# A change to a kernel

A Trainium2 kernel in raw Bass. Each change is traced through the code before it is run; then its result is given, and at the end why.

## The inputs

From the reference program:

~~~python
kernel_name = 'mk_audio_tower_d1_tok_audfeat512_r4_da5b27'
~~~

The reference program's inputs, by name, type and shape:

~~~text
x: float32 [32, 750, 128]
L0_tok_W: float32 [2048, 128]
L0_tok_b: float32 [128]
L0_tok_gamma: float32 [128]
L0_tok_beta: float32 [128]
L0_attn_gamma: float32 [128]
L0_attn_w_qkv: float32 [128, 1536]
L0_attn_b_qkv: float32 [1536]
L0_attn_w_a: float32 [128, 512]
L0_attn_b_a: float32 [512]
L0_attn_w_out: float32 [512, 128]
L0_attn_b_out: float32 [128]
L0_ffn_router_w: float32 [16, 128]
L0_ffn_router_b: float32 [16]
L0_ffn_w1: float32 [16, 512, 128]
L0_ffn_b1: float32 [16, 512]
L0_ffn_w2: float32 [16, 128, 512]
L0_ffn_b2: float32 [16, 128]
~~~

## The kernel

This version passes the check below. Parts that the changes do not touch are left out, as marked.

~~~python
from contextlib import ExitStack
import concourse.bass as bass
from concourse import mybir
F32 = mybir.dt.float32
F32R = mybir.dt.float32r
U32 = mybir.dt.uint32
I32 = mybir.dt.int32
ALU = mybir.AluOpType
ACT = mybir.ActivationFunctionType
AX_X = mybir.AxisListType.X
BATCH, SEQ, D = 32, 750, 128
TOKEN_SIZE, STRIDE = 16, 8
WIN = (SEQ - TOKEN_SIZE) // STRIDE + 1
CELLS = WIN + TOKEN_SIZE // STRIDE - 1
HALVES = TOKEN_SIZE // STRIDE
HEADS, DH = 8, 64
INNER = HEADS * DH
CHUNKS = INNER // 128
EXPERTS, FF = 16, 512
FFC = FF // 128
TOKENS = BATCH * WIN
GB = 4
GROUPS = BATCH // GB
GT = GB * WIN
BLOCK = 128
CAP = TOKENS + BLOCK
CAP += -CAP % BLOCK
BLOCKS = (2 * TOKENS + EXPERTS * (BLOCK - 1)) // BLOCK
DUMMY = EXPERTS * CAP
ROW = D + 2
NO_ROW = 2 * TOKENS
PACKED = 6
TABLE = BLOCKS + 2 * PACKED
EPS = 1e-5
LOG_CAP = 87.3
SCALE = DH ** -0.5
CONST = {}
CONST_COLS = 0
# ... lines 39 to 43 left out
ROWS = {}
ROWS_COLS = 0
# ... lines 46 to 48 left out
COLS = {}
COLS_COLS = 0
# ... lines 51 to 54 left out
SLOTS = 8
OUT_STEPS = 8
POOL_OUT = (1, 4)
OUT_ORDER = (0, 1, 2, 3, 4, 5, 6, 7)
PARTS = 4
OB = BATCH // OUT_STEPS
X_SPLIT = 2 * GB * CELLS
def at(n, size=1):
    return bass.ds(n, size) if not isinstance(n, int) else slice(n, n + size)
def build(nc, x, tok_w, proj_w, out_w, w1, w2, b2, consts, rows, cols, block_nos, out):
# ... lines 65 to 68 left out
    def sb(name, shape, dt=F32, stack=ctx):
        return stack.enter_context(nc.sbuf_tensor(name, shape, dt))
    def sem(name):
        return ctx.enter_context(nc.semaphore(name))
    with ctx:
# ... lines 74 to 76 left out
        def const_of(name, p=128):
            a, n = CONST[name]
            return const[0:p, a:a + n]
        def row_of(name):
            a, n = ROWS[name]
            return row[:, a:a + n]
        def col_of(name, i=0):
            return col[:, COLS[name][0] + i:COLS[name][0] + i + 1]
# ... lines 85 to 92 left out
        running = sb("running", [WIN, GB + 1, EXPERTS])
        XG = STRIDE * GB * CELLS
# ... lines 95 to 141 left out
        counts = sb("counts", [WIN, 2, GB, EXPERTS], stack=phase_2)
        xm = [sb(f"xm{u}", [WIN, 2, GB, ROW], stack=phase_2) for u in range(2)]
        xmT = sb("xmT", [128, GT], stack=phase_2)
# ... lines 145 to 154 left out
        chosen = sb("chosen", [WIN, 2, GB, EXPERTS], stack=phase_2)
        both = sb("both", [WIN, GB, EXPERTS], stack=phase_2)
        rank = sb("rank", [WIN, GB, EXPERTS], stack=phase_2)
        ranked = sb("ranked", [WIN, GB, EXPERTS], stack=phase_2)
        place = sb("place", [WIN, 2, GB, EXPERTS], stack=phase_2)
        place_8 = sb("place_8", [WIN, 2 * GB, 8], stack=phase_2)
        place_4 = sb("place_4", [WIN, 2 * GB, 4], stack=phase_2)
        place_2 = sb("place_2", [WIN, 2 * GB, 2], stack=phase_2)
        place_f = sb("place_f", [WIN, 2 * GB], stack=phase_2)
        place_u = [sb(f"place_u{u}", [WIN, 2 * GB], U32, phase_2) for u in range(2)]
# ... lines 165 to 194 left out
        bank = [ctx.enter_context(nc.psum_tensor(f"bank{i}", [128, 512], F32)) for i in range(8)]
        sorted_rows = nc.dram_tensor("sorted_rows", (DUMMY + BLOCK, ROW), F32).ap()
        results = nc.dram_tensor("results", (2 * TOKENS, D), F32).ap()
# ... lines 198 to 226 left out
        qT_done = sem("qT_done")
        xmT_done = sem("xmT_done")
        router_ps = sem("router_ps")
        logits_done = sem("logits_done")
        q_done = sem("q_done")
        kb_done = sem("kb_done")
# ... lines 233 to 235 left out
        sim_done = sem("sim_done")
        xm_done = sem("xm_done")
        h2_done = sem("h2_done")
        xmT_ps = sem("xmT_ps")
        both_done = sem("both_done")
        oT_done = sem("oT_done")
        prefix_ps = sem("prefix_ps")
        av_done = sem("av_done")
        xT_ps = sem("xT_ps")
        packed_done = sem("packed_done")
        xT_done = sem("xT_done")
        w1_done = sem("w1_done")
        hidden_ps = sem("hidden_ps")
# ... lines 249 to 259 left out
        clip_done = sem("clip_done")
        scan_done = sem("scan_done")
        cum_done = sem("cum_done")
        inv_done = sem("inv_done")
        neg_b_done = sem("neg_b_done")
        log_start_done = sem("log_start_done")
        counts_done = sem("counts_done")
        shift3_done = sem("shift3_done")
        xm_twice = sem("xm_twice")
        shifted_done = sem("shifted_done")
        exp_done = sem("exp_done")
        pad_done = sem("pad_done")
        running_done = sem("running_done")
# ... lines 273 to 277 left out
        base2_done = sem("base2_done")
        root2_done = sem("root2_done")
        length_done = sem("length_done")
        guarded_done = sem("guarded_done")
        inverse_done = sem("inverse_done")
        scale2_done = sem("scale2_done")
        hb_done = sem("hb_done")
        stat3_done = sem("stat3_done")
        dve_go = sem("dve_go")
        mv3_done = sem("mv3_done")
        var3_done = sem("var3_done")
        top_logit_done = sem("top_logit_done")
        sum_done = sem("sum_done")
# ... lines 291 to 296 left out
        place_done = sem("place_done")
        chosen_done = sem("chosen_done")
        table_step = sem("table_step")
        yg_done = sem("yg_done")
        rstd1_done = sem("rstd1_done")
        scaled_done = sem("scaled_done")
        pool_go = sem("pool_go")
        rank_done = sem("rank_done")
        ranked_done = sem("ranked_done")
        place_8_done = sem("place_8_done")
        place_4_done = sem("place_4_done")
        place_2_done = sem("place_2_done")
        place_f_done = sem("place_f_done")
        placed_done = sem("placed_done")
        rstd3_done = sem("rstd3_done")
        dest_done = sem("dest_done")
        xv_in1 = sem("xv_in1")
        tails_out0 = sem("tails_out0")
        tails_out1 = sem("tails_out1")
        x_in = (x_in0, x_in1)
        part_in = [sem(f"part_in{k}") for k in range(PARTS)]
        tails_out = (tails_out0, tails_out1)
        scattered = (scattered0, scattered1)
        xv_in = (xv_in0, xv_in1)
        xb_in = [sem(f"xb_in{u}") for u in range(SLOTS)]
# ... lines 322 to 324 left out
        ident_w = const[0:WIN, CONST["ident"][0]:CONST["ident"][0] + WIN]
# ... lines 326 to 330 left out
        first_row = const_of("first_row", WIN).rearrange("p (b e) -> p b e", b=GB)
        b_a = col[:, COLS["b_a"][0]:COLS["b_a"][0] + CHUNKS]
        b1_all = col[:, COLS["b1"][0]:COLS["b1"][0] + EXPERTS * FFC]
        router_w = col[:, COLS["router_w"][0]:COLS["router_w"][0] + EXPERTS]
        def w_part(k):
            n = TOKEN_SIZE * D // PARTS
            return slice(k * n, (k + 1) * n)
        def x_part(k):
            n = XG // PARTS
            return slice(k * n, (k + 1) * n)
        def pad_tails(eng, half):
            for e in range(half, EXPERTS, 2):
                start = eng.value_load(tail_at[0:1, e:e + 1], min_val=e * CAP, max_val=e * CAP + TOKENS)
                eng.dma_start(sorted_rows[bass.ds(start, BLOCK), :], pad[:]).then_inc(tails_out[half], 16)
        def load_results(eng, t):
            for k in OUT_ORDER:
                a = t * TOKENS + k * OB * WIN
                y = (y1, y2)[t][k]
                eng.dma_start(y[:], results[a:a + OB * WIN, :].rearrange("(b i) d -> i b d", i=WIN)).then_inc(y_in[k], 16)
        def add_results(eng, k):
            eng.wait_ge(y_in[k], 32)
            h = h_all[:, k * OB * D:(k + 1) * OB * D]
            f1, f2 = (y[k][:].rearrange("p b d -> p (b d)") for y in (y1, y2))
            eng.tensor_tensor(f1, f1, f2, ALU.add).then_inc(summed[k], 1)
            eng.wait_ge(summed[k], 1)
            eng.tensor_tensor(f1, f1, h, ALU.add).then_inc(summed[k], 1)
        def store_out(eng, half):
            for k in OUT_ORDER[half::2]:
                eng.wait_ge(summed[k], 2)
                eng.dma_start(out[k * OB:(k + 1) * OB].rearrange("b i d -> i b d"), y1[k][:]).then_inc(out_done, 16)
        def by_row(a):
            return a.rearrange("p (b d) -> p b d", b=GB)
        def each_row(name):
            return row_of(name).unsqueeze(1).to_broadcast([WIN, GB, D])
        def spread(a):
            return a.unsqueeze(2).to_broadcast([WIN, GB, EXPERTS])
# ... lines 367 to 393 left out
            def steps(j, slot, role, first):
                word = None
                if eng is not nc.gpsimd:
                    word = eng.value_load(packed[0:1, at(j - first)], min_val=0, max_val=EXPERTS ** PACKED - 1)
                def expert(i):
                    return word // EXPERTS ** (i + first) % EXPERTS
                for k in range(2 if role == 0 else 4):
                    step(j + k, (slot + k) % SLOTS, role if role == 2 else j + k, lambda lag: expert(k - lag))
# ... lines 402 to 408 left out
        def has_group(role, lag):
            return 0 <= role - lag < GROUPS
        def has_unit(role, c, lag):
            return 0 <= CHUNKS * role + c - lag < CHUNKS * GROUPS
        def has_block(role, lag):
            return 0 <= role - lag < BLOCKS
# ... lines 415 to 435 left out
            def stage_v(g, u):
                t = at(g * GT, GT)
                sp.dma_start(xv_hi[u][:].bitcast(F32), xsT_hi[:, t].bitcast(F32)).then_inc(xv_in[u], 16)
                sp.dma_start(xv_lo[u][:].bitcast(F32), xsT_lo[:, t].bitcast(F32)).then_inc(xv_in[u], 16)
# ... lines 440 to 462 left out
            def load_block(j, slot):
                start = sp.value_load(blk_row[0:1, at(j)], min_val=0, max_val=DUMMY)
                sp.dma_start(xb[slot][:], sorted_rows[bass.ds(start, BLOCK), :]).then_inc(xb_in[slot], 16)
# ... lines 466 to 481 left out
        def _(pe):
            def split_matmul(dst, w_hi, w_lo, m_hi, m_lo, first, last):
                pe.matmul(dst, w_hi, m_hi, start=first, stop=False)
                pe.matmul(dst, w_hi, m_lo, start=False, stop=False)
                return pe.matmul(dst, w_lo, m_hi, start=False, stop=last)
            def step(g, u, role):
                def windows(t, r, half):
                    return t[:].rearrange("p (r b n) -> p r b n", r=STRIDE, b=GB)[:, r, :, half:half + WIN]
                def main(r0, r1):
                    for r in range(r0, r1):
                        for half in range(HALVES):
                            w = slice((r * HALVES + half) * D, (r * HALVES + half + 1) * D)
                            mm = split_matmul(bank[u][:, 0:GT], tw_hi[:, w], tw_lo[:, w], windows(x_hi[u], r, half),
                                              windows(x_lo[u], r, half), r == 0 and half == 0,
                                              r == STRIDE - 1 and half == HALVES - 1)
                    return mm
# ... lines 498 to 528 left out
            def project(dst, first_col, g):
                w = slice(first_col, first_col + 128)
                t = at(g * GT, GT)
                return split_matmul(dst[:, 0:GT], pw_hi[:, w], pw_lo[:, w], xsT_hi[:, t], xsT_lo[:, t], True, True)
            def project_a(g, c):
                project(bank[0], 3 * INNER + c * 128, g).then_inc(a_done, 1)
            def project_v(u, b):
                t = slice(b * WIN, (b + 1) * WIN)
                w = slice(2 * INNER, 3 * INNER)
                pe.matmul(bank[5][0:WIN, :], xv_hi[u][:, t], pw_hi[:, w], start=True, stop=False)
                pe.matmul(bank[5][0:WIN, :], xv_lo[u][:, t], pw_hi[:, w], start=False, stop=False)
                pe.matmul(bank[5][0:WIN, :], xv_hi[u][:, t], pw_lo[:, w], start=False, stop=True).then_inc(v_done, 1)
            def start():
                pe.wait_ge(xsT_done, 2)
                pe.wait_ge(pw_done, 1)
                project_a(0, 0)
                pe.wait_ge(e_done, 1)
                project_a(0, 1)
                pe.wait_ge(xv_in0, 32)
                project_v(0, 0)
                pe.wait_ge(vT_done, 1)
                project_v(0, 1)
            def unit(g, u, role, c):
                n = g * CHUNKS + c
                if has_unit(role, c, -2):
                    pe.wait_ge(e_done, n + 2)
                    project_a(g if c + 2 < CHUNKS else g + 1, (c + 2) % CHUNKS)
                if c == 3 and has_group(role, 2):
                    pe.wait_ge(qT_done, n if has_unit(role, c, 1) else GROUPS * CHUNKS)
                    pe.wait_ge(xmT_done, g - 1)
                    for b in range(GB):
                        mm = pe.matmul(bank[1][0:WIN, GT + b * EXPERTS:GT + (b + 1) * EXPERTS], xmT[:, b * WIN:(b + 1) * WIN],
                                       router_w, start=True, stop=True)
                    mm.then_inc(router_ps, 1)
                if has_unit(role, c, 0):
                    if has_unit(role, c, 1):
                        pe.wait_ge(qT_done, n)
                    if c == 0 and has_group(role, 3):
                        pe.wait_ge(logits_done, g - 2)
                    project(bank[1], c * 128, g).then_inc(q_done, 1)
                    if has_unit(role, c, 1):
                        pe.wait_ge(kb_done, n)
                    project(bank[4], INNER + c * 128, g).then_inc(k_done, 1)
                if has_unit(role, c, 1):
                    pe.wait_ge(qT_done, n)
                    pe.wait_ge(kT_done, n)
                    if has_unit(role, c, 2):
                        pe.wait_ge(attn_done, n * 2 - 2)
                    for hd in range(2):
                        f = slice(hd * DH, (hd + 1) * DH)
                        for b in range(GB):
                            t = slice(b * WIN, (b + 1) * WIN)
                            mm = pe.matmul(bank[6 + hd][0:WIN, t], kT[(c + 1) % 2][f, t], qT[(c + 1) % 2][f, t],
                                           start=True, stop=True)
                        mm.then_inc(sim_done, 1)
                if c == 2 and has_group(role, 2):
                    pe.wait_ge(xm_done, g - 1)
                    pe.wait_ge(h2_done, g - 1)
                    for b in range(GB):
                        mm = pe.transpose(bank[3][:, b * WIN:(b + 1) * WIN], xm[u][:, 0, b, 0:D], ident_w)
                    mm.then_inc(xmT_ps, 1)
                if has_unit(role, c, -2) and (c + 2) // CHUNKS + role < GROUPS:
                    pe.wait_ge(vT_done, n + 2)
                    w = u if c < 2 else 1 - u
                    if c == 2:
                        pe.wait_ge(xv_in[w], g * 16 + (48 if u else 32))
                    project_v(w, (c + 2) % CHUNKS)
                if c == 1 and has_group(role, 3):
                    pe.wait_ge(both_done, g - 2)
                    pe.wait_ge(oT_done, n - 2 if has_unit(role, c, 3) else GROUPS * CHUNKS)
                    m = both[:].rearrange("p b e -> p (b e)")
                    pe.matmul(bank[2][0:WIN, GT:GT + GB * EXPERTS], const_of("before", WIN), m, start=True, stop=True)
                    pe.matmul(bank[2][0:WIN, GT + GB * EXPERTS:GT + 2 * GB * EXPERTS], const_of("ones", WIN), m, start=True,
                              stop=True).then_inc(prefix_ps, 1)
                if has_unit(role, c, 2):
                    pe.wait_ge(attn_done, n * 2 - 2)
                    if has_unit(role, c, 3):
# ... lines 606 to 609 left out
                    for hd in range(2):
                        h0 = (2 * ((c + 2) % CHUNKS) + hd) * DH
                        for b in range(GB):
                            t = slice(b * WIN, (b + 1) * WIN)
                            mm = pe.matmul(bank[2][hd * DH:(hd + 1) * DH, t], v[w][:, b, h0:h0 + DH],
                                           attnT[c % 2][:, hd, t], start=True, stop=True)
                    mm.then_inc(av_done, 1)
                if c == 2 and has_group(role, 1):
                    pe.wait_ge(oT_done, g * CHUNKS)
                    if has_group(role, 2):
                        pe.wait_ge(xmT_done, g - 1)
                    if role == 1:
                        pe.wait_ge(ow_in, 16)
# ... lines 623 to 628 left out
            def turn_block(j, slot):
                pe.transpose(bank[slot % 2][:, 0:BLOCK], xb[slot][:, 0:D], ident).then_inc(xT_ps, 1)
# ... lines 631 to 660 left out
        def _(act):
            act.preload_act_table_set("gelu_and_others")
            def split_hi(g, u):
                act.activation(x_hi[u][:], x_raw[u][:], ACT.Copy).then_inc(hi_done, 1)
# ... lines 665 to 673 left out
            def step(g, u, role):
# ... lines 675 to 690 left out
                if has_group(role, 3):
                    act.wait_ge(t2_done, g - 2)
                    act.activation(xsT_hi[:, at((g - 3) * GT, GT)], bank[3][:, 0:GT], ACT.Copy).then_inc(xsT_hi_done, 1)
            def exp_minus_a(c, k, reused):
                act.wait_ge(a_done, k + 1)
                if reused:
                    act.wait_ge(log_done, k - 1)
                act.activation(growth[c % 2][:], bank[0][:, 0:GT], ACT.Exp, bias=neg_b_a[:, c:c + 1], scale=-1.0).then_inc(e_done, 1)
            def log(c, k, reused):
                act.wait_ge(clip_done, k + 1)
                if reused:
                    act.wait_ge(scan_done, k)
                act.activation(log_growth[:, :, 1:WIN + 1], growth[c % 2][:].rearrange("p (b i) -> p b i", b=GB),
                               ACT.Ln).then_inc(log_done, 1)
            def cumulate(c, k, reused):
                act.wait_ge(scan_done, k + 1)
                if reused:
                    act.wait_ge(qT_done, k - 1)
                    act.wait_ge(kT_done, k - 1)
                act.activation(a_cum[c % 2][:], log_sum[:, :, 1:WIN + 1], ACT.Exp, scale=-1.0).then_inc(cum_done, 1)
                act.activation(a_inv[c % 2][:], log_sum[:, :, 1:WIN + 1], ACT.Exp).then_inc(inv_done, 1)
            def start():
                act.preload_act_table_set("natural_log_exp_and_others")
                act.wait_ge(main_done, GROUPS)
                act.wait_ge(neg_b_done, 1)
                act.wait_ge(log_start_done, 1)
                exp_minus_a(0, 0, False)
                exp_minus_a(1, 1, False)
                log(0, 0, False)
                cumulate(0, 0, False)
            def unit(g, u, role, c):
                n = g * CHUNKS + c
                if has_unit(role, c, -1):
                    log((c + 1) % CHUNKS, n + 1, True)
                if c == 2 and has_group(role, 3):
                    act.wait_ge(prefix_ps, g - 2)
                    if has_unit(role, c, 3):
                        act.wait_ge(av_done, n - 2)
                    act.activation(counts[:].rearrange("p t b e -> p (t b e)"), bank[2][0:WIN, GT:GT + 2 * GB * EXPERTS],
                                   ACT.Copy).then_inc(counts_done, 1)
                if has_unit(role, c, 3):
                    act.wait_ge(av_done, n - 2)
                    if c == 3 and has_group(role, 1):
                        act.wait_ge(proj_done, g)
                    act.activation(oT[(c + 1) % CHUNKS][:], bank[2][:, 0:GT], ACT.Copy).then_inc(oT_done, 1)
                if has_unit(role, c, -2):
                    exp_minus_a((c + 2) % CHUNKS, n + 2, True)
                if has_unit(role, c, -1):
                    cumulate((c + 1) % CHUNKS, n + 1, has_unit(role, c, 1))
                if has_unit(role, c, 0):
                    act.wait_ge(k_done, n + 1)
                    if has_unit(role, c, 2):
                        act.wait_ge(kT_done, n - 1)
                    act.activation(kb[c % 2][:], bank[4][:, 0:GT], ACT.Identity, bias=col_of("b_k", c)).then_inc(kb_done, 1)
                if c == 1 and has_group(role, 2):
                    act.wait_ge(shift3_done, g - 1)
                    if has_group(role, 3):
                        act.wait_ge(scattered[u], (g - u - 2) * (GB * 16) + 16)
                    for b in range(GB):
                        ins = act.activation(xm[u][:, 0, b, 0:D], h_all[:, at((g - 2) * (GB * D) + b * D, D)], ACT.Identity,
                                             bias=shift3[:, b:b + 1], scale=rstd3[:, b:b + 1])
                    ins.then_inc(xm_done, 1)
                if c == 2 and has_group(role, 2):
                    act.wait_ge(xmT_ps, g - 1)
                    act.activation(xmT[:], bank[3][:, 0:GT], ACT.Copy).then_inc(xmT_done, 1)
                if c == 3 and has_group(role, 2):
                    act.activation(xm[u][:, 1, :, 0:D], xm[u][:, 0, :, 0:D], ACT.Copy).then_inc(xm_twice, 1)
                if c == 3 and has_group(role, 2):
                    act.wait_ge(shifted_done, g - 1)
                    act.activation(expd[:], shifted[:], ACT.Exp).then_inc(exp_done, 1)
            tokenizer_and_attention(act, step, start, unit)
# ... lines 762 to 765 left out
            def block_step(j, slot, role, expert):
                if has_block(role, 0):
                    p = slot % 2
                    e = expert(0)
                    act.wait_ge(hidden_ps, j + 1)
                    for f in range(FFC):
                        ins = act.activation(hT[p][:, f, :], bank[4 + p][:, f * BLOCK:(f + 1) * BLOCK], ACT.Gelu,
                                             bias=b1_all[:, bass.ds(e * FFC + f, 1)])
                    ins.then_inc(hidden_done, 1)
            expert_steps(act, block_step)
            for u in range(SLOTS):
# ... lines 777 to 780 left out
        def _(dve):
# ... lines 782 to 785 left out
            def split_lo(g, u):
                dve.tensor_tensor(x_lo[u][:, X_SPLIT:], x_raw[u][:, X_SPLIT:], x_hi[u][:, X_SPLIT:].bitcast(F32),
                                  ALU.subtract).then_inc(lo_v_done, 1)
# ... lines 789 to 851 left out
            def clip(c, k):
                dve.wait_ge(e_done, k + 1)
                dve.tensor_scalar(growth[c % 2][:], growth[c % 2][:], 1.0, 1e10, ALU.add, ALU.min).then_inc(clip_done, 1)
            def scan(k, reused):
                dve.wait_ge(log_done, k + 1)
                if reused:
                    dve.wait_ge(inv_done, k)
                dve.tensor_tensor_scan(log_sum[:].rearrange("p b i -> p (b i)"), log_growth[:].rearrange("p b i -> p (b i)"),
                                       const_of("log_cap"), 0.0, ALU.add, ALU.min).then_inc(scan_done, 1)
            def store_v(w, b, count):
                dve.wait_ge(v_done, count)
                dve.tensor_tensor(v[w][:, b, :], bank[5][0:WIN, :], row_of("b_v"), ALU.add).then_inc(vT_done, 1)
            def start():
                dve.wait_ge(main_done, GROUPS)
                dve.memset(log_growth[:, :, 0:1], 0.0).then_inc(log_start_done, 1)
                clip(0, 0)
                clip(1, 1)
                scan(0, False)
                store_v(0, 0, 1)
                store_v(0, 1, 2)
            def unit(g, u, role, c):
                n = g * CHUNKS + c
                if has_unit(role, c, -1):
                    scan(n + 1, True)
                if has_unit(role, c, 0):
                    dve.wait_ge(q_done, n + 1)
                    dve.wait_ge(cum_done, n + 1)
                    dve.scalar_tensor_tensor(qT[c % 2][:], bank[1][:, 0:GT], col_of("b_q", c),
                                             a_cum[c % 2][:].rearrange("p b i -> p (b i)"), ALU.add, ALU.mult).then_inc(qT_done, 1)
                if c == 3 and has_group(role, 2):
                    router_logits(g, role)
                if has_unit(role, c, -2):
                    clip((c + 2) % CHUNKS, n + 2)
                def mask(hd):
                    dve.wait_ge(sim_done, n * 2 - 1 + hd)
                    if hd == 0 and has_unit(role, c, 3):
                        dve.wait_ge(av_done, n - 2)
                    dve.tensor_tensor(attnT[(c + 1) % 2][:, hd, :], bank[6 + hd][0:WIN, 0:GT], causal,
                                      ALU.mult).then_inc(attn_done, 1)
                if has_unit(role, c, 1):
                    mask(0)
                if has_unit(role, c, 0):
                    dve.wait_ge(kb_done, n + 1)
                    dve.wait_ge(inv_done, n + 1)
                    dve.scalar_tensor_tensor(kT[c % 2][:], a_inv[c % 2][:].rearrange("p b i -> p (b i)"), 1e8,
                                             kb[c % 2][:], ALU.min, ALU.mult).then_inc(kT_done, 1)
                if has_unit(role, c, 1):
                    mask(1)
                if has_unit(role, c, -2) and (c + 2) // CHUNKS + role < GROUPS:
                    store_v(u if c < 2 else 1 - u, (c + 2) % CHUNKS, n + 3)
                if c == 0 and has_group(role, 3):
                    choose(g, u)
                if c == 0 and has_group(role, 2):
                    statistics_3(g)
                if c == 3 and has_group(role, 1):
                    residual(g)
            def residual(g):
                dve.wait_ge(proj_done, g)
                dve.wait_ge(hb_done, g)
                h = at((g - 1) * (GB * D), GB * D)
                dve.tensor_tensor(h_all[:, h], bank[3][0:WIN, :], h_all[:, h], ALU.add).then_inc(h2_done, 1)
                dve.wait_ge(const_in, 48)
                dve.wait_ge(h2_done, g)
                for b in range(GB):
                    ins = dve.bn_stats(stat3[:, b, :], h_all[:, at((g - 1) * (GB * D) + b * D, D)])
                ins.then_inc(stat3_done, 1)
            def statistics_3(g):
                dve.wait_ge(stat3_done, g - 1)
                dve.sem_inc(dve_go, 1)
                for b in range(GB):
                    ins = dve.bn_aggr(mv3[:, b, :], stat3[:, b, :])
                ins.then_inc(mv3_done, 1)
                dve.wait_ge(mv3_done, g - 1)
                dve.tensor_scalar(neg_mean3[:], mv3[:, :, 0], -1.0, None, ALU.mult)
                dve.tensor_scalar(var3[:], mv3[:, :, 1], EPS, None, ALU.add).then_inc(var3_done, 1)
            def router_logits(g, role):
                dve.wait_ge(router_ps, g - 1)
                if has_group(role, 0):
                    dve.wait_ge(q_done, (g + 1) * CHUNKS)
                dve.tensor_tensor(logits[:].rearrange("p b e -> p (b e)"), bank[1][0:WIN, GT:GT + GB * EXPERTS], row_of("router_b"),
                                  ALU.add).then_inc(logits_done, 1)
                dve.wait_ge(logits_done, g - 1)
                dve.tensor_reduce(top_logit[:], logits[:], AX_X, ALU.max).then_inc(top_logit_done, 1)
                dve.wait_ge(top_logit_done, g - 1)
                dve.tensor_tensor(shifted[:], logits[:], spread(top_logit[:]), ALU.subtract).then_inc(shifted_done, 1)
            def choose(g, u):
                dve.wait_ge(exp_done, g - 2)
                dve.tensor_reduce(exp_sum[:], expd[:], AX_X, ALU.add).then_inc(sum_done, 1)
                dve.wait_ge(sum_done, g - 2)
                dve.reciprocal(exp_rec[:], exp_sum[:]).then_inc(rec_done, 1)
                dve.wait_ge(rec_done, g - 2)
                dve.tensor_tensor(probs[:], expd[:], spread(exp_rec[:]), ALU.mult).then_inc(probs_done, 1)
                dve.wait_ge(const_in, 48)
                dve.wait_ge(probs_done, g - 2)
                for b in range(GB):
                    ins = dve.max(top8[:, b, :], probs[:, b, :])
                ins.then_inc(top8_done, 1)
                dve.wait_ge(const_in, 48)
                dve.wait_ge(top8_done, g - 2)
                for b in range(GB):
                    ins = dve.max_index(top8_at[:, b, :], top8[:, b, :], probs[:, b, :])
                ins.then_inc(top8_at_done, 1)
                dve.tensor_copy(xm[1 - u][:, :, :, D + 1], top8[:, :, 0:2].rearrange("p b t -> p t b")).then_inc(gates_done, 1)
                dve.wait_ge(top8_at_done, g - 2)
                dve.tensor_copy(top8_atf[:], top8_at[:]).then_inc(top8_atf_done, 1)
                dve.wait_ge(top8_atf_done, g - 2)
                dve.wait_ge(place_done, g - 2)
                for t in range(2):
                    ins = dve.tensor_tensor(chosen[:, t], expert_no, spread(top8_atf[:, :, t]), ALU.is_equal)
                ins.then_inc(chosen_done, 1)
                dve.wait_ge(chosen_done, g - 2)
                dve.tensor_tensor(both[:], chosen[:, 0], chosen[:, 1], ALU.add).then_inc(both_done, 1)
# ... lines 964 to 1008 left out
            def prepare(j, p, e):
                dve.tensor_copy(w1_blk[p][:], w1_all[:, bass.ds(e * FF, FF)]).then_inc(w1_done, 1)
                dve.wait_ge(xT_ps, j + 1)
                dve.tensor_copy(xbT[p][:], bank[p][:, 0:BLOCK]).then_inc(xT_done, 1)
            prepare(0, 0, dve.value_load(packed[0:1, 0:1], min_val=0, max_val=EXPERTS ** PACKED - 1) % EXPERTS)
            def block_step(j, slot, role, expert):
                if has_block(role, -1):
                    if has_block(role, 1):
                        dve.wait_ge(hidden_ps, j)
                    prepare(j + 1, (slot + 1) % 2, expert(-1))
                if has_block(role, 1):
                    p, last = (slot + 1) % 2, (slot - 1) % SLOTS
                    e = expert(1)
                    dve.wait_ge(y_ps, j)
                    dve.tensor_tensor(yb[p][:], bank[6 + p][:, 0:D], b2_all[:, bass.ds(e * D, D)], ALU.add).then_inc(yb_done, 1)
                    dve.wait_ge(yb_done, j)
                    dve.tensor_scalar(yg[last][:], yb[p][:], xb[last][:, D + 1:D + 2], None, ALU.mult).then_inc(yg_done, 1)
# ... lines 1026 to 1030 left out
        def _(pool):
            def split_lo(g, u):
                pool.tensor_tensor(x_lo[u][:, 0:X_SPLIT], x_raw[u][:, 0:X_SPLIT], x_hi[u][:, 0:X_SPLIT].bitcast(F32),
                                   ALU.subtract).then_inc(lo_p_done, 1)
# ... lines 1035 to 1041 left out
            def step(g, u, role):
                if has_group(role, 1):
# ... lines 1044 to 1047 left out
                    pool.wait_ge(rstd1_done, g)
                    pool.tensor_tensor(shift1[:], neg_mean1[:], rstd1[:], ALU.mult).then_inc(shift1_done, 1)
                if has_group(role, 2):
                    pool.wait_ge(base2_done, g - 1)
# ... lines 1052 to 1055 left out
                if has_group(role, 1):
                    pool.wait_ge(normed_done, g)
                    pool.tensor_tensor(by_row(scaled[:]), by_row(normed[1 - u][:]), each_row("gamma"), ALU.mult).then_inc(scaled_done, 1)
                    pool.wait_ge(scaled_done, g)
                    pool.tensor_tensor(by_row(h_all[:, at((g - 1) * (GB * D), GB * D)]), by_row(scaled[:]), each_row("beta"), ALU.add).then_inc(h_done, 1)
            def scatter(g, u, batches):
                for b in batches:
                    for t in range(2):
                        pool.indirect_dma_start(sorted_rows, bass.IndirectOffsetOnAxis(ap=place_u[1 - u][:, t * GB + b:t * GB + b + 1], axis=0),
                                                xm[1 - u][:, t, b, :], None).then_inc(scattered[1 - u], 16)
            def start():
                pool.sem_inc(place_done, 1)
            def sort_group(g, u, role):
                pool.wait_ge(counts_done, g - 2)
                pool.wait_ge(running_done, (g - 3) * (GB + 1) + 1)
                pool.sem_inc(pool_go, 1)
                pool.tensor_copy(running[:, 0, :], running[:, GB, :]).then_inc(running_done, 1)
                for b in range(GB):
                    pool.wait_ge(running_done, (g - 3) * (GB + 1) + 2 + b)
                    pool.tensor_tensor(running[:, b + 1, :], counts[:, 1, b, :], running[:, b, :], ALU.add).then_inc(running_done, 1)
                pool.tensor_tensor(rank[:], counts[:, 0], running[:, 0:GB, :], ALU.add).then_inc(rank_done, 1)
                pool.wait_ge(rank_done, g - 2)
                pool.tensor_tensor(ranked[:], rank[:], first_row, ALU.add).then_inc(ranked_done, 1)
                pool.wait_ge(ranked_done, g - 2)
                for t in range(2):
                    ins = pool.tensor_tensor(place[:, t], chosen[:, t], ranked[:], ALU.mult)
                ins.then_inc(place_done, 1)
                pool.wait_ge(place_done, g - 1)
                p = place[:].rearrange("p t b e -> p (t b) e")
                pool.tensor_tensor(place_8[:], p[:, :, 0:8], p[:, :, 8:16], ALU.add).then_inc(place_8_done, 1)
                pool.wait_ge(place_8_done, g - 2)
                pool.tensor_tensor(place_4[:], place_8[:, :, 0:4], place_8[:, :, 4:8], ALU.add).then_inc(place_4_done, 1)
                pool.wait_ge(place_4_done, g - 2)
                pool.tensor_tensor(place_2[:], place_4[:, :, 0:2], place_4[:, :, 2:4], ALU.add).then_inc(place_2_done, 1)
                pool.wait_ge(place_2_done, g - 2)
                pool.tensor_tensor(place_f[:], place_2[:, :, 0], place_2[:, :, 1], ALU.add).then_inc(place_f_done, 1)
                pool.wait_ge(place_f_done, g - 2)
                pool.sem_inc(pool_go, 1)
                pool.tensor_copy(place_u[1 - u][:], place_f[:]).then_inc(placed_done, 1)
            def unit(g, u, role, c):
                if c == 0 and has_group(role, 2):
                    pool.wait_ge(var3_done, g - 1)
                    pool.tensor_tensor(rstd3[:], var3[:], power[:, 0:GB], ALU.pow).then_inc(rstd3_done, 1)
                    pool.wait_ge(rstd3_done, g - 1)
                    pool.tensor_tensor(shift3[:], neg_mean3[:], rstd3[:], ALU.mult).then_inc(shift3_done, 1)
                if c == 0 and has_group(role, 0):
                    h = by_row(h_all[:, at(g * (GB * D), GB * D)])
                    pool.tensor_tensor(h, h, each_row("b_out"), ALU.add).then_inc(hb_done, 1)
                if c == 1 and has_group(role, 2):
                    if has_group(role, 3):
                        pool.wait_ge(scattered[u], (g - u - 2) * (GB * 16) + 16)
                        pool.sem_inc(pool_go, 1)
                    pool.tensor_copy(xm[u][:, :, :, D].bitcast(U32), result_row).then_inc(dest_done, 1)
                    pool.wait_ge(dest_done, g * 2 - 3)
                    pool.tensor_tensor(result_row, result_row, group_tokens, ALU.add).then_inc(dest_done, 1)
                    pool.wait_ge(dest_done, g * 2 - 2)
                if c == 2 and has_group(role, 3):
                    sort_group(g, u, role)
                    pool.wait_ge(placed_done, g - 2)
                    pool.wait_ge(gates_done, g - 2)
                    pool.wait_ge(dest_done, g * 2 - 4)
                    pool.wait_ge(xm_twice, g - 2)
                    pool.sem_inc(pool_go, 1)
                if c >= 2 and has_group(role, 3):
                    scatter(g, u, range(2 * c - 4, 2 * c - 2))
            tokenizer_and_attention(pool, step, start, unit)
            def block_step(j, slot, role, expert):
                if has_block(role, 1):
                    last = (slot - 1) % SLOTS
                    pool.wait_ge(yg_done, j)
                    pool.sem_inc(pool_go, 1)
                    pool.indirect_dma_start(results, bass.IndirectOffsetOnAxis(ap=xb[last][:, D:D + 1].bitcast(U32), axis=0),
                                            yg[last][:], None, bounds_check=NO_ROW - 1, oob_is_err=False).then_inc(y_out[last], 16)
# ... lines 1129 to 1131 left out
def shape_constants(np):
    f = np.float32
    i = np.arange(WIN)
    parts = {
        "ident": np.eye(128),
        "causal": np.tile(np.where(i[None, :] >= i[:, None], SCALE, 0.0), (1, GB)),
        "before": (i[:, None] < i[None, :]).astype(f),
        "ones": np.ones((WIN, WIN)),
        "log_cap": np.tile(np.where(np.arange(WIN + 1) == 0, 0.0, LOG_CAP), (128, GB)),
        "first_row": np.tile(np.arange(EXPERTS) * CAP, (128, GB)),
        "expert": np.tile(np.arange(EXPERTS), (128, GB)),
# ... lines 1143 to 1145 left out
        "power": np.tile(np.repeat([-0.5, 0.5], GB), (128, 1)),
# ... lines 1147 to 1151 left out
def kernel(x, L0_tok_W, L0_tok_b, L0_tok_gamma, L0_tok_beta, L0_attn_gamma, L0_attn_w_qkv, L0_attn_b_qkv, L0_attn_w_a,
# ... lines 1153 to 1156 left out
    def repeated(a, n):
        return np.broadcast_to(np.asarray(a).reshape(1, -1), (n, np.asarray(a).size))
    def columns(a):
        return np.asarray(a).reshape(-1, 128).T
    used = np.asarray(x)[:, :CELLS * STRIDE].reshape(GROUPS, GB, CELLS, STRIDE, D)
    rows = np.zeros((WIN, ROWS_COLS), np.float32)
    for name, a in (("gamma", L0_tok_gamma), ("beta", L0_tok_beta), ("b_out", L0_attn_b_out),
                    ("b_v", np.asarray(L0_attn_b_qkv)[2 * INNER:]), ("router_b", np.tile(L0_ffn_router_b, GB))):
# ... lines 1165 to 1185 left out
    args = [nc.dram_tensor(name, a.shape, mybir.dt.from_np(a.dtype), kind="ExternalInput").ap() for name, a in arrays.items()]
    out = nc.dram_tensor("out_dram", (BATCH, WIN, D), F32, kind="ExternalOutput").ap()
# ... lines 1188 to 1191 left out
~~~

## The check

Each version is built for the chip and then run in the instruction-level simulator with its race detector on. The run must end, and the outputs must be finite and agree with the reference within bounds. A version can fail by a data race, a semaphore race, a deadlock, NaN or inf, wrong values, a read of memory that it has not written, or a refusal by the build. The simulator fills memory that was never written with NaN and refuses most reads of bytes that still belong to an earlier tile. The race detector takes semaphore waits and drains, with what follows from them, as order. Queue order serves between TensorE's matmuls and transposes, except in the row-tile case below; on another engine it does not order a compute instruction's write after an earlier compute instruction's read, whatever the distance. It also counts as data races, when nothing orders them, two engines on one PSUM bank and 32-partition quadrant, reads included; two matmuls from different row tiles of one tiling mode into one bank and quadrant; and two Pool instructions in which different Q7 cores both read or both write the same 16 partitions, the cores being counted from each operand's start partition. A wait on an engine's compute instruction covers its earlier compute instructions. Most reads of SBUF or PSUM bytes last written under another tensor's name are refused, padding included.

## Change 1, to the kernel above

~~~diff
--- before.py
+++ after.py
@@ -239,6 +239,7 @@
         xmT_ps = sem("xmT_ps")
         both_done = sem("both_done")
         oT_done = sem("oT_done")
+        counts_done = sem("counts_done")
         prefix_ps = sem("prefix_ps")
         av_done = sem("av_done")
         xT_ps = sem("xT_ps")
@@ -263,7 +264,6 @@
         inv_done = sem("inv_done")
         neg_b_done = sem("neg_b_done")
         log_start_done = sem("log_start_done")
-        counts_done = sem("counts_done")
         shift3_done = sem("shift3_done")
         xm_twice = sem("xm_twice")
         shifted_done = sem("shifted_done")
@@ -300,19 +300,19 @@
         yg_done = sem("yg_done")
         rstd1_done = sem("rstd1_done")
         scaled_done = sem("scaled_done")
+        rstd3_done = sem("rstd3_done")
         pool_go = sem("pool_go")
+        dest_done = sem("dest_done")
+        placed_done = sem("placed_done")
+        tails_out0 = sem("tails_out0")
+        tails_out1 = sem("tails_out1")
+        xv_in1 = sem("xv_in1")
         rank_done = sem("rank_done")
         ranked_done = sem("ranked_done")
         place_8_done = sem("place_8_done")
         place_4_done = sem("place_4_done")
         place_2_done = sem("place_2_done")
         place_f_done = sem("place_f_done")
-        placed_done = sem("placed_done")
-        rstd3_done = sem("rstd3_done")
-        dest_done = sem("dest_done")
-        xv_in1 = sem("xv_in1")
-        tails_out0 = sem("tails_out0")
-        tails_out1 = sem("tails_out1")
         x_in = (x_in0, x_in1)
         part_in = [sem(f"part_in{k}") for k in range(PARTS)]
         tails_out = (tails_out0, tails_out1)
@@ -342,6 +342,37 @@
             for e in range(half, EXPERTS, 2):
                 start = eng.value_load(tail_at[0:1, e:e + 1], min_val=e * CAP, max_val=e * CAP + TOKENS)
                 eng.dma_start(sorted_rows[bass.ds(start, BLOCK), :], pad[:]).then_inc(tails_out[half], 16)
+        def sort_group(eng, g, u):
+            eng.wait_ge(counts_done, g - 2)
+            eng.wait_ge(running_done, (g - 3) * (GB + 1) + 1)
+            if eng is nc.gpsimd:
+                eng.sem_inc(pool_go, 1)
+            eng.tensor_copy(running[:, 0, :], running[:, GB, :]).then_inc(running_done, 1)
+            for b in range(GB):
+                eng.wait_ge(running_done, (g - 3) * (GB + 1) + 2 + b)
+                eng.tensor_tensor(running[:, b + 1, :], counts[:, 1, b, :], running[:, b, :], ALU.add).then_inc(running_done, 1)
+            eng.tensor_tensor(rank[:], counts[:, 0], running[:, 0:GB, :], ALU.add).then_inc(rank_done, 1)
+            eng.wait_ge(rank_done, g - 2)
+            eng.tensor_tensor(ranked[:], rank[:], first_row, ALU.add).then_inc(ranked_done, 1)
+            eng.wait_ge(ranked_done, g - 2)
+            for t in range(2):
+                ins = eng.tensor_tensor(place[:, t], chosen[:, t], ranked[:], ALU.mult)
+            ins.then_inc(place_done, 1)
+            eng.wait_ge(place_done, g - 1)
+            p = place[:].rearrange("p t b e -> p (t b) e")
+            eng.tensor_tensor(place_8[:], p[:, :, 0:8], p[:, :, 8:16], ALU.add).then_inc(place_8_done, 1)
+            eng.wait_ge(place_8_done, g - 2)
+            eng.tensor_tensor(place_4[:], place_8[:, :, 0:4], place_8[:, :, 4:8], ALU.add).then_inc(place_4_done, 1)
+            eng.wait_ge(place_4_done, g - 2)
+            eng.tensor_tensor(place_2[:], place_4[:, :, 0:2], place_4[:, :, 2:4], ALU.add).then_inc(place_2_done, 1)
+            eng.wait_ge(place_2_done, g - 2)
+            eng.tensor_tensor(place_f[:], place_2[:, :, 0], place_2[:, :, 1], ALU.add).then_inc(place_f_done, 1)
+            eng.wait_ge(place_f_done, g - 2)
+            if eng is nc.gpsimd:
+                eng.sem_inc(pool_go, 1)
+            eng.tensor_copy(place_u[1 - u][:], place_f[:]).then_inc(placed_done, 1)
+        def turned(role):
+            return bank[3] if role < GROUPS else bank[4]
         def load_results(eng, t):
             for k in OUT_ORDER:
                 a = t * TOKENS + k * OB * WIN
@@ -548,18 +579,20 @@
                 project_v(0, 0)
                 pe.wait_ge(vT_done, 1)
                 project_v(0, 1)
+            def router(g, queries, role):
+                pe.wait_ge(qT_done, queries)
+                pe.wait_ge(xmT_done, g - 1)
+                for b in range(GB):
+                    mm = pe.matmul(bank[1][0:WIN, GT + b * EXPERTS:GT + (b + 1) * EXPERTS], xmT[:, b * WIN:(b + 1) * WIN],
+                                   router_w, start=True, stop=True)
+                mm.then_inc(router_ps, 1)
             def unit(g, u, role, c):
                 n = g * CHUNKS + c
                 if has_unit(role, c, -2):
                     pe.wait_ge(e_done, n + 2)
                     project_a(g if c + 2 < CHUNKS else g + 1, (c + 2) % CHUNKS)
-                if c == 3 and has_group(role, 2):
-                    pe.wait_ge(qT_done, n if has_unit(role, c, 1) else GROUPS * CHUNKS)
-                    pe.wait_ge(xmT_done, g - 1)
-                    for b in range(GB):
-                        mm = pe.matmul(bank[1][0:WIN, GT + b * EXPERTS:GT + (b + 1) * EXPERTS], xmT[:, b * WIN:(b + 1) * WIN],
-                                       router_w, start=True, stop=True)
-                    mm.then_inc(router_ps, 1)
+                if c == 3 and role < GROUPS and has_group(role, 2):
+                    router(g, n, role)
                 if has_unit(role, c, 0):
                     if has_unit(role, c, 1):
                         pe.wait_ge(qT_done, n)
@@ -584,9 +617,13 @@
                 if c == 2 and has_group(role, 2):
                     pe.wait_ge(xm_done, g - 1)
                     pe.wait_ge(h2_done, g - 1)
+                    if role >= GROUPS:
+                        pe.wait_ge(kb_done, GROUPS * CHUNKS)
                     for b in range(GB):
-                        mm = pe.transpose(bank[3][:, b * WIN:(b + 1) * WIN], xm[u][:, 0, b, 0:D], ident_w)
+                        mm = pe.transpose(turned(role)[:, b * WIN:(b + 1) * WIN], xm[u][:, 0, b, 0:D], ident_w)
                     mm.then_inc(xmT_ps, 1)
+                    if role >= GROUPS:
+                        router(g, GROUPS * CHUNKS, role)
                 if has_unit(role, c, -2) and (c + 2) // CHUNKS + role < GROUPS:
                     pe.wait_ge(vT_done, n + 2)
                     w = u if c < 2 else 1 - u
@@ -596,6 +633,8 @@
                 if c == 1 and has_group(role, 3):
                     pe.wait_ge(both_done, g - 2)
                     pe.wait_ge(oT_done, n - 2 if has_unit(role, c, 3) else GROUPS * CHUNKS)
+                    if role > GROUPS:
+                        pe.wait_ge(counts_done, g - 3)
                     m = both[:].rearrange("p b e -> p (b e)")
                     pe.matmul(bank[2][0:WIN, GT:GT + GB * EXPERTS], const_of("before", WIN), m, start=True, stop=True)
                     pe.matmul(bank[2][0:WIN, GT + GB * EXPERTS:GT + 2 * GB * EXPERTS], const_of("ones", WIN), m, start=True,
@@ -709,6 +748,10 @@
                     act.wait_ge(kT_done, k - 1)
                 act.activation(a_cum[c % 2][:], log_sum[:, :, 1:WIN + 1], ACT.Exp, scale=-1.0).then_inc(cum_done, 1)
                 act.activation(a_inv[c % 2][:], log_sum[:, :, 1:WIN + 1], ACT.Exp).then_inc(inv_done, 1)
+            def copy_counts(g):
+                act.wait_ge(prefix_ps, g - 2)
+                act.activation(counts[:].rearrange("p t b e -> p (t b e)"), bank[2][0:WIN, GT:GT + 2 * GB * EXPERTS],
+                               ACT.Copy).then_inc(counts_done, 1)
             def start():
                 act.preload_act_table_set("natural_log_exp_and_others")
                 act.wait_ge(main_done, GROUPS)
@@ -722,17 +765,18 @@
                 n = g * CHUNKS + c
                 if has_unit(role, c, -1):
                     log((c + 1) % CHUNKS, n + 1, True)
-                if c == 2 and has_group(role, 3):
-                    act.wait_ge(prefix_ps, g - 2)
-                    if has_unit(role, c, 3):
-                        act.wait_ge(av_done, n - 2)
-                    act.activation(counts[:].rearrange("p t b e -> p (t b e)"), bank[2][0:WIN, GT:GT + 2 * GB * EXPERTS],
-                                   ACT.Copy).then_inc(counts_done, 1)
+                if c == 2 and role < GROUPS and has_group(role, 3):
+                    act.wait_ge(av_done, n - 2)
+                    copy_counts(g)
                 if has_unit(role, c, 3):
                     act.wait_ge(av_done, n - 2)
                     if c == 3 and has_group(role, 1):
                         act.wait_ge(proj_done, g)
                     act.activation(oT[(c + 1) % CHUNKS][:], bank[2][:, 0:GT], ACT.Copy).then_inc(oT_done, 1)
+                if c == 1 and role >= GROUPS and has_group(role, 3):
+                    if role == GROUPS:
+                        act.wait_ge(av_done, GROUPS * CHUNKS)
+                    copy_counts(g)
                 if has_unit(role, c, -2):
                     exp_minus_a((c + 2) % CHUNKS, n + 2, True)
                 if has_unit(role, c, -1):
@@ -752,7 +796,7 @@
                     ins.then_inc(xm_done, 1)
                 if c == 2 and has_group(role, 2):
                     act.wait_ge(xmT_ps, g - 1)
-                    act.activation(xmT[:], bank[3][:, 0:GT], ACT.Copy).then_inc(xmT_done, 1)
+                    act.activation(xmT[:], turned(role)[:, 0:GT], ACT.Copy).then_inc(xmT_done, 1)
                 if c == 3 and has_group(role, 2):
                     act.activation(xm[u][:, 1, :, 0:D], xm[u][:, 0, :, 0:D], ACT.Copy).then_inc(xm_twice, 1)
                 if c == 3 and has_group(role, 2):
@@ -903,6 +947,8 @@
                     choose(g, u)
                 if c == 0 and has_group(role, 2):
                     statistics_3(g)
+                if c == 1 and role >= GROUPS and has_group(role, 3):
+                    sort_group(dve, g, u)
                 if c == 3 and has_group(role, 1):
                     residual(g)
             def residual(g):
@@ -1065,33 +1111,6 @@
                                                 xm[1 - u][:, t, b, :], None).then_inc(scattered[1 - u], 16)
             def start():
                 pool.sem_inc(place_done, 1)
-            def sort_group(g, u, role):
-                pool.wait_ge(counts_done, g - 2)
-                pool.wait_ge(running_done, (g - 3) * (GB + 1) + 1)
-                pool.sem_inc(pool_go, 1)
-                pool.tensor_copy(running[:, 0, :], running[:, GB, :]).then_inc(running_done, 1)
-                for b in range(GB):
-                    pool.wait_ge(running_done, (g - 3) * (GB + 1) + 2 + b)
-                    pool.tensor_tensor(running[:, b + 1, :], counts[:, 1, b, :], running[:, b, :], ALU.add).then_inc(running_done, 1)
-                pool.tensor_tensor(rank[:], counts[:, 0], running[:, 0:GB, :], ALU.add).then_inc(rank_done, 1)
-                pool.wait_ge(rank_done, g - 2)
-                pool.tensor_tensor(ranked[:], rank[:], first_row, ALU.add).then_inc(ranked_done, 1)
-                pool.wait_ge(ranked_done, g - 2)
-                for t in range(2):
-                    ins = pool.tensor_tensor(place[:, t], chosen[:, t], ranked[:], ALU.mult)
-                ins.then_inc(place_done, 1)
-                pool.wait_ge(place_done, g - 1)
-                p = place[:].rearrange("p t b e -> p (t b) e")
-                pool.tensor_tensor(place_8[:], p[:, :, 0:8], p[:, :, 8:16], ALU.add).then_inc(place_8_done, 1)
-                pool.wait_ge(place_8_done, g - 2)
-                pool.tensor_tensor(place_4[:], place_8[:, :, 0:4], place_8[:, :, 4:8], ALU.add).then_inc(place_4_done, 1)
-                pool.wait_ge(place_4_done, g - 2)
-                pool.tensor_tensor(place_2[:], place_4[:, :, 0:2], place_4[:, :, 2:4], ALU.add).then_inc(place_2_done, 1)
-                pool.wait_ge(place_2_done, g - 2)
-                pool.tensor_tensor(place_f[:], place_2[:, :, 0], place_2[:, :, 1], ALU.add).then_inc(place_f_done, 1)
-                pool.wait_ge(place_f_done, g - 2)
-                pool.sem_inc(pool_go, 1)
-                pool.tensor_copy(place_u[1 - u][:], place_f[:]).then_inc(placed_done, 1)
             def unit(g, u, role, c):
                 if c == 0 and has_group(role, 2):
                     pool.wait_ge(var3_done, g - 1)
@@ -1110,7 +1129,8 @@
                     pool.tensor_tensor(result_row, result_row, group_tokens, ALU.add).then_inc(dest_done, 1)
                     pool.wait_ge(dest_done, g * 2 - 2)
                 if c == 2 and has_group(role, 3):
-                    sort_group(g, u, role)
+                    if role < GROUPS:
+                        sort_group(pool, g, u)
                     pool.wait_ge(placed_done, g - 2)
                     pool.wait_ge(gates_done, g - 2)
                     pool.wait_ge(dest_done, g * 2 - 4)
~~~

### Trace

1. The hunks, in order.
   - `counts_done`, `rstd3_done`, `dest_done`, `placed_done`, `tails_out*` and `xv_in1` are declared at other positions.
   - `sort_group(eng, g, u)` becomes shared. It touches running, rank, ranked, place, place_8/4/2/f, place_u and their semaphores.
   - `turned(role)` picks bank 3 or bank 4.
   - PE: `router` is factored out and for role >= 8 runs in c == 2 after the transposes. The transposes go to `turned(role)` with a `kb_done` wait, and the prefix matmuls gain `wait_ge(counts_done, g - 3)` for role > 8.
   - ACT: `copy_counts` moves to c == 1 for role >= 8, and the xmT copy reads `turned(role)`.
   - DVE: `sort_group(dve, g, u)` runs at c == 1 for role >= 8.
   - Pool: its own `sort_group` is removed, and is called only for role < 8.

2. Numbers: WIN = 92, GB = 4, GT = 368, GROUPS = 8, CHUNKS = 4. Group lag 2 covers roles 2..9 and lag 3 covers 3..10. `tokenizer_and_attention` is left out; the units are taken in the order that the counts imply, with g = 7, 8, 9, 10 at the end. Bank columns reach 368 + 128 = 496, inside 512.

3. Semaphore declarations: each moved name is still declared exactly once, before use. Lines 322 to 324 are left out, so nothing is concluded from positions.

4. Bank 4 at role 8, c == 2: could the transposes overwrite a k projection still being read? PE waits `kb_done` 32, ACT's last read of bank 4. At role 9 the earlier reader is ACT's xmT copy of role 8. `pe.wait_ge(xmT_done, g - 1)` inside router(8) has already waited for it. The expert phase reuses bank 4 after router(9) has waited `xmT_done` 8. Bank 4 is ordered.

5. Router in c == 2: bank 1, columns 368 to 431, was last read by DVE `router_logits(7)`. PE waits `h2_done` 7 first; residual(7) follows router_logits(7) on DVE in role 7, c == 3, and a wait on it covers the earlier read. At role 9, `h2_done` 8 does the same. The q readers are covered by `qT_done` 32. The xmT overwrite at role 9 waits `xmT_ps` 8, which follows router(8) on PE.

6. Does the router's new wait on `xmT_done` 7 form a cycle? ACT at role 8, c == 2 needs `av_done` 34 - 2 = 32, issued by PE at c == 1, then `xmT_ps` 7, issued just before the router. It needs nothing later from PE.

7. Counts at role 8, c == 1: ACT does the oT copy on `av_done` 31, waits `av_done` 32, then `prefix_ps` 6. PE in c == 1 waits `both_done` 6 (DVE, c == 0) and `oT_done` 31 (ACT, just before), writes prefix, then needs `attn_done` 64, which is DVE's mask at n = 32. No cycle appears. The ACT read of bank 2 follows both the prefix and the last av matmuls. At role 9 PE waits `counts_done` 6, the copy of role 8; at role 10 it waits 7. Bank 2 closes.

8. The counts buffer itself: Pool's reads in sort_group(7) precede its `place_done` increment to 6 (1 from `start`, one per group from g = 3). choose(8) waits `place_done` 6, then `both_done` 6 leads to `prefix_ps` 6 and ACT's write. Ordered.

9. Handover from Pool to DVE: sort_group(7) runs on Pool at role 7, c == 2; sort_group(8) runs on DVE at role 8, c == 1. Running: 1 + 5*5 = 26 increments exist after g = 7, and DVE waits `running_done` 5*5 + 1 = 26. Rank and ranked: Pool's last reads of both come before `place_done` 6, which choose(8) waits for. These close.

10. `place`: DVE writes `place[:, t]` in group 8. Pool's reader in group 7 is `eng.tensor_tensor(place_8[:], p[:, :, 0:8], p[:, :, 8:16], ALU.add)`, issued after `place_done` 6. Is DVE ordered after that read? Of group 7's accesses to `place`, `place_done` 6 covers only the writes. The other DVE waits before its write are:
   - `counts_done` 6;
   - `running_done` up to 5*5 + 2 + 3 = 30, the increments past 26 being DVE's own;
   - `rank_done` 6 and `ranked_done` 6, whose last increments are DVE's own and whose Pool ones precede the read.

11. An indirect route through ACT: `counts_done` 6 comes from ACT at role 8, c == 1. ACT's next wait that reaches Pool's later work is `shift3_done` 7 for xm, but in `unit` the xm block follows `copy_counts`. ACT's previous such waits, at role 7, c == 1, are `shift3_done` 6 and `scattered[1]`, both from before sort_group(7).

12. Through PE: before prefix(8) it waits `both_done` 6 and `oT_done` 31. Its `xm_done` 7 wait comes only at c == 2. Its role 7 waits reach `xm_done` 6. Through DVE: residual(7) brought `hb_done` 7, which Pool issues at role 6, c == 0, still before the sort; choose(8) adds `exp_done` 6 and `statistics_3(8)` adds `stat3_done` 7. Neither reaches Pool's place_8 read. Hence the DVE write of `place` has no order after Pool's group 7 read.

13. The same gap continues: DVE's write of `place_8` is unordered with Pool's place_4 read of it. DVE's `place_8_done` increment is unordered with Pool's `wait_ge(place_8_done, 5)`, and `place_done` 7 with Pool's `wait_ge(place_done, 6)`. These semaphore troubles come after the place write, since that write precedes its own increment. In the old code the place write sat on Pool after its own `placed_done` 5 wait.

14. Remaining places. place_u[1] at role 8: Pool waited `scattered[1]` at role 7, c == 1, before `place_done` 6. place_u[0] at role 9: ACT waited `scattered[0]` at role 8, c == 1, ahead of `counts_done` 7. Pool's scatter waits `placed_done` 6 for DVE's copy. Operands are SBUF fp32 at partition 0, and the uint32 cast is an ordinary VectorE copy, so the build should accept them.

15. Weighing: bank moves and counts hold, and no cycle is found. The fault is the handover at role 8: DVE overwrites `place`, and soon `place_8`, with no wait covering Pool's tail of sort_group(7). In time the Pool read is probably long past, so values would be right, but a detector that between two engines takes only waits and drains, with what follows from them, as order should report it. The data race is met before the semaphore ones. Remaining doubt lies in the unseen driver of the roles. The forecast is a data race.

Verdict before the run: it fails with a data race (chance of passing: 14 in 100).

### Result

The version failed with a data race.

~~~text
RaceCondition: Single-core race (core 0)
WRITE(place) without proper synchronization with prior op READ(place) which is Pool instruction #184, but this WRITE is only synchronized with Pool instructions through #183.
Prior Instruction I-6449 :  PL TensorTensor wait:S[place_done]>=6 out=[dt.float32@place_8_set:[[64, 92], [1, 64]]] in=[dt.float32@place_set:[[128, 92], [16, 8], [1, 8]], dt.float32@place_set+8:[[128, 92], [16, 8], [1, 8]]] op=AluOpType.add  update:S[place_8_done]++1
Current Instruction I-5463 : DVE TensorTensor wait:S[ranked_done]>=6 out=[dt.float32@place_set:[[128, 92], [1, 64]]] in=[dt.float32@chosen_set:[[128, 92], [1, 64]], dt.float32@ranked_set:[[64, 92], [1, 64]]] op=AluOpType.mult 
~~~

## Trying a fix

Step 10 found it: Pool instruction #184, waiting `place_done` 6, reads `place`; the DVE write, waiting `ranked_done` 6, is synchronized only through #183. DVE must wait for `placed_done` 5 before `sort_group(8)`, which also closes the `place_8` and semaphore gaps of step 13.

~~~diff
--- before.py
+++ after.py
@@ -949,4 +949,5 @@
                     statistics_3(g)
                 if c == 1 and role >= GROUPS and has_group(role, 3):
+                    dve.wait_ge(placed_done, g - 3)
                     sort_group(dve, g, u)
                 if c == 3 and has_group(role, 1):
~~~

`placed_done` 5 is raised by Pool's last instruction of `sort_group(7)`, so it covers every Pool read and semaphore wait there. At g = 9 and 10 the counts 6 and 7 are DVE's own. Pool reaches count 5 without anything from DVE at role 8, so no cycle appears. The remaining risk is a fault hidden behind this one, in left-out lines such as the reuse of `phase_2` memory. Chance of passing: 85 in 100.

The patched version passed the check.

The run confirms that the wait closes the race, and the check met no second fault behind it; the patched version was not run on a chip. The patch cures the fault. It gives up a possible overlap: DVE's running sums and ranks of group 8 could run beside the end of Pool's group 7 sort if the wait stood just before the first write of `place`. That placement was not tried.

## Why change 1 failed

The rule, from the check's text, is that between two engines only waits, drains and what follows from them count as order, and that a wait on an engine's compute instruction covers its earlier compute instructions. A semaphore raised by the writer of `place` says nothing about a later reader. Before the change every sort ran on Pool, which had waited for its own `placed_done` before the next group's sort.

The Trainium skill's architecture overview says that engines run in parallel and that unsynchronized access to one memory is a real hazard. DVE first passes through choose, PE, ACT and the running sums, so damage on a chip is unlikely but not excluded; not run.

The trace in hindsight. The forecast was right. Step 10 decided it, and steps 11 and 12 rightly shut the indirect routes through ACT, PE and DVE. The counts 6, 26, 30 and `attn_done` 64 recount correctly. Step 13 is false in one part: DVE's increment of `place_done` to 7 does not race with Pool's `wait_ge(place_done, 6)`. In choose(8) DVE has waited for the six increments which that wait counts, and an increment ordered after those is safe. So of the two semaphore gaps of step 13 that the fix set out to close, only the one of `place_8_done` was real: nothing ordered DVE's increment after Pool's fifth or after Pool's wait for it. That gap and the one on the `place_8` buffer are not shown by the message; by the code the patched version has neither, since `placed_done` 5 follows all those Pool reads and waits. The order of roles in step 2 rested on the left-out `tokenizer_and_attention`; the waits in the message fit it. The patched version keeps the bank moves and passes, which bears out step 15 on banks and cycles and settles its doubt about the unseen driver, for the simulator.

To carry over. When a chain over shared scratch buffers moves from one engine to another partway through the groups, check that the new engine's first write of each buffer waits, directly or through other waits, for the old engine's last read of it; the semaphore of that buffer's producer does not cover that read.
